# A change to a kernel

A Trainium2 kernel in raw Bass. Each change is traced through the code before it is run; then its result is given, and at the end why.

## The inputs

From the reference program:

~~~python
kernel_name = 'mk_vit_tower_cls_d2_tok_img256_r4_4430fb'
~~~

The reference program's inputs, by name, type and shape:

~~~text
x: float32 [32, 1, 224, 224]
cls_tok: float32 [1, 1, 64]
L0_tok_W: float32 [64, 49]
L0_tok_b: float32 [64]
L0_tok_pos: float32 [1, 1024, 64]
L0_attn_wq: float32 [64, 64]
L0_attn_wk: float32 [64, 64]
L0_attn_wv: float32 [64, 64]
L0_attn_wa: float32 [64, 128]
L0_attn_wg: float32 [64, 64]
L0_attn_wo: float32 [64, 64]
L0_attn_gn_weight: float32 [64]
L0_attn_gn_bias: float32 [64]
L0_attn_bias: float32 [64]
L0_ffn_attention_mask: float32 [8, 1, 1, 1024]
L0_ffn_wr: float32 [64, 1]
L0_ffn_br: float32 [1]
L0_ffn_w1: float32 [64, 256]
L0_ffn_b1: float32 [256]
L0_ffn_w2: float32 [256, 64]
L0_ffn_b2: float32 [64]
L1_attn_W_ih: float32 [64, 64]
L1_attn_W_hh: float32 [64, 64]
L1_attn_b_ih: float32 [64]
L1_attn_b_hh: float32 [64]
L1_ffn_ln1_w: float32 [64]
L1_ffn_ln2_w: float32 [64]
L1_ffn_wq: float32 [64, 64]
L1_ffn_wk: float32 [32, 64]
L1_ffn_wv: float32 [32, 64]
L1_ffn_wo: float32 [64, 64]
L1_ffn_router_w: float32 [8, 64]
L1_ffn_w1: float32 [8, 170, 64]
L1_ffn_w2: float32 [8, 64, 170]
L1_ffn_w3: float32 [8, 170, 64]
~~~

## The kernel

This version passes the check below. Parts that the changes do not touch are left out, as marked.

~~~python
import numpy as np
import concourse.bass as bass
from concourse import mybir
from contextlib import ExitStack
F32 = mybir.dt.float32
BF16 = mybir.dt.bfloat16
ALU = mybir.AluOpType
ACT = mybir.ActivationFunctionType
AX = mybir.AxisListType
B = 32
D = 64
T = 1025
CH = 257
HP = 2 * CH
TP = 2 * HP
PD = 49
KSEL = 511
NH, NKV, HD = 4, 2, 16
TB, NTB = 114, 9
SB, NSB = 128, 8
TC, NTC = 342, 3
TQ = TC * NTC
NE, HID = 8, 170
NTL = -(-NE * HID // 128)
RB = 103
# ... lines 26 to 28 left out
TERMS = [(0, 0), (0, 1), (1, 0), (1, 1), (0, 2), (2, 0)]
NT = len(TERMS)
# ... lines 31 to 35 left out
    def sb(self, ctx, name, shape, dt=F32):
        return ctx.enter_context(self.nc.sbuf_tensor(name, shape, dt))
    def ps(self, ctx, name, shape, dt=F32):
        return ctx.enter_context(self.nc.psum_tensor(name, shape, dt))
    def sem(self, name):
        self.used.append(self.sems.enter_context(self.nc.semaphore(name)))
        return self.used[-1]
# ... lines 43 to 50 left out
def wait_alone(eng, sem, value, passed):
    eng.wait_ge(sem, value)
    eng.sem_inc(passed, 1)
def mm2(nc, out, lhsT, rhs, start=True, stop=True):
    for c in range(2):
        last = nc.tensor.matmul(out[:, c, 0:CH], lhsT, rhs[:, c, :], start=start, stop=stop)
    return last
# ... lines 58 to 74 left out
def embed_phase(nc, P, A, H):
    with ExitStack() as c:
# ... lines 77 to 86 left out
        with nc.Block() as block:
            @block.sync
            def _(sp):
                with sp.Fori(0, B // 2) as j:
# ... lines 91 to 95 left out
            def _(pe):
                pe.sem_inc(patch_free, 2)
                with pe.Fori(0, B // 2) as j:
                    for k in range(2):
# ... lines 100 to 102 left out
                        last = mm2(nc, emb[k], wtok[:], patch[k])
                        last.then_inc(emb_ready, 1)
# ... lines 105 to 107 left out
            def _(dve):
                nc.vector.tensor_scalar(pos[0:64, 1:HP], pos[0:64, 1:HP], tokb[0:64, 0:1], None, ALU.add)
                nc.vector.tensor_scalar(pos[64:128, :], pos[64:128, :], tokb[64:128, 0:1], None,
                                        ALU.add).then_inc(posb_ready, 1)
# ... lines 112 to 114 left out
                with dve.Fori(0, B // 2) as j:
                    for k in range(2):
                        i = 2 * j + k
                        dve.wait_ge(emb_ready, i + 1)
                        nc.vector.tensor_tensor(H[:, i, :, :], emb[k][:, :, 0:CH], pos2,
                                                ALU.add).then_inc(emb_free, 1)
def norm_phase(nc, P, name, cst, src, dst, eps, centre, spill=None):
    with ExitStack() as c:
# ... lines 123 to 130 left out
        with nc.Block() as block:
# ... lines 132 to 137 left out
            def _(pe):
                with pe.Fori(0, B // 2) as j:
# ... lines 140 to 150 left out
            def _(act):
                act.preload_act_table_set("natural_log_exp_and_others")
                act.sem_inc(var_read, 2)
                with act.Fori(0, B // 2) as j:
# ... lines 155 to 161 left out
                    for k in range(2):
                        i = 2 * j + k
                        act.wait_ge(var_ready, i + 1)
                        nc.scalar.activation(lg[k][:], var[k][:, :, 0:CH], ACT.Ln, bias=eps).then_inc(var_read, 1)
# ... lines 166 to 171 left out
            def _(dve):
                dve.sem_inc(normed, 2)
                with dve.Fori(0, B // 2) as j:
                    for k in range(2):
# ... lines 176 to 178 left out
                        nc.vector.tensor_tensor(dst[:, i, :, :], left, rs[k][:], ALU.mult).then_inc(normed, 1)
def gate_phase(nc, P, A, H, XN):
    with ExitStack() as c:
# ... lines 182 to 189 left out
        with nc.Block() as block:
            @block.tensor
            def _(pe):
                pe.wait_ge(wo_scaled, 1)
                with pe.Fori(0, B // 2) as j:
# ... lines 195 to 203 left out
            def _(act):
                act.preload_act_table_set("silu_and_others")
                with act.Fori(0, B // 2) as j:
# ... lines 207 to 211 left out
            def _(dve):
                nc.vector.tensor_scalar(wo[:], wo[:], gnb[:, 0:1], None, ALU.mult).then_inc(wo_scaled, 1)
                dve.sem_inc(y_added, 2)
                with dve.Fori(0, B // 2) as j:
                    for k in range(2):
                        i = 2 * j + k
                        dve.wait_ge(y_ready, i + 1)
                        nc.vector.scalar_tensor_tensor(H[:, i, :, :], y[k][:, :, 0:CH], ab[:, 0:1], H[:, i, :, :],
                                                       ALU.add, ALU.add).then_inc(y_added, 1)
def token_weight_phase(nc, P, A, XN, wr_rows):
    with ExitStack() as c:
# ... lines 223 to 228 left out
        with nc.Block() as block:
            @block.tensor
            def _(pe):
                with pe.Fori(0, B // 2) as j:
# ... lines 233 to 237 left out
            def _(act):
# ... lines 239 to 241 left out
                with act.Fori(0, B // 2) as j:
# ... lines 243 to 249 left out
            def _(sp):
                with sp.Fori(0, B // 2) as j:
# ... lines 252 to 260 left out
def top_phase(nc, P, wr_rows, sel_rows):
    with ExitStack() as c:
        w = P.sb(c, "top_w", [B, TP])
# ... lines 264 to 267 left out
        with nc.Block() as block:
# ... lines 269 to 275 left out
            def _(dve):
# ... lines 277 to 279 left out
                with dve.Fori(0, (KSEL + 1) // 8) as r:
# ... lines 281 to 287 left out
                nc.vector.tensor_tensor(w[:, 0:T], left[:, 0:T], w[:, 0:T], ALU.mult).then_inc(step, 1)
                nc.vector.memset(w[:, T:TP], 0.0).then_inc(step, 1)
def mlp_phase(nc, P, A, H, XN, sel_rows):
    with ExitStack() as c:
# ... lines 292 to 302 left out
        with nc.Block() as block:
            @block.sync
            def _(sp):
                with sp.Fori(0, B // 2) as j:
# ... lines 307 to 314 left out
            def _(pe):
                with pe.Fori(0, B // 2) as j:
# ... lines 317 to 321 left out
                    for k in range(2):
# ... lines 323 to 325 left out
                        for m in range(4):
                            last = mm2(nc, y[k], w2[:, m, :], act_out[k][:, m, :, :], m == 0, m == 3)
                        last.then_inc(y_ready, 1)
            @block.scalar
            def _(act):
                act.preload_act_table_set("gelu_apprx_tanh_and_others")
                act.sem_inc(gelu_ready, 2)
                with act.Fori(0, B // 2) as j:
# ... lines 334 to 340 left out
            def _(pool):
                with pool.Fori(0, B // 2) as j:
                    for k in range(2):
                        i = 2 * j + k
                        nc.gpsimd.tensor_tensor(H[:, i, :, :], H[:, i, :, :], XN[:, i, :, :], op=ALU.add)\
                            .then_inc(r_ready, 1)
            @block.vector
            def _(dve):
                dve.sem_inc(y_read, 2)
                dve.sem_inc(t_ready, 2)
                with dve.Fori(0, B // 2) as j:
                    for k in range(2):
# ... lines 353 to 356 left out
                        nc.vector.scalar_tensor_tensor(tmp[k][:], y[k][:, :, 0:CH], b2[:, 0:1], sel[k][:],
                                                       ALU.add, ALU.mult).then_inc(y_read, 1)
                    for k in range(2):
# ... lines 360 to 362 left out
                        nc.vector.tensor_tensor(H[:, i, :, :], H[:, i, :, :], tmp[k][:], ALU.add).then_inc(t_ready, 1)
                dve.wait_ge(t_ready, B + 2)
def rnn_phase(nc, P, A, H, XN):
    with ExitStack() as c:
# ... lines 367 to 373 left out
        with nc.Block() as block:
            @block.tensor
            def _(pe):
                with pe.Fori(0, B // 2) as j:
# ... lines 378 to 386 left out
            def _(act):
                act.preload_act_table_set("exp_and_others")
                act.wait_ge(bias_ready, 1)
                with act.Fori(0, B // 2) as j:
# ... lines 391 to 398 left out
            def _(dve):
                nc.vector.tensor_tensor(bih[:], bih[:], bhh[:], ALU.add).then_inc(bias_ready, 1)
# ... lines 401 to 403 left out
                with dve.Fori(0, B // 2) as j:
                    for k in range(2):
# ... lines 406 to 408 left out
                        nc.vector.tensor_tensor(H[:, i, :, :], H[:, i, :, :], hid[k][:], ALU.add).then_inc(added, 1)
def qkv_phase(nc, P, A, HN, cst, parts_d, va_d):
    NQK = (NH + NKV) * HD
    with ExitStack() as c:
        wq = P.sb(c, "wqkv", [128, 2, 2, 128])
        ln1 = P.sb(c, "ln1", [128, 1])
        cos, sin = P.sb(c, "cos", [NQK, TP]), P.sb(c, "sin", [NQK, TP])
        qc = [P.sb(c, f"qc{k}", [NQK, TP]) for k in range(2)]
        qs = [P.sb(c, f"qs{k}", [NQK, TP]) for k in range(2)]
        r1 = [P.sb(c, f"r1_{k}", [NQK, TP]) for k in range(2)]
        part = [P.sb(c, f"part{k}", [NQK, 3, TP], BF16) for k in range(2)]
        vt = [P.sb(c, f"vt{k}", [128, TP]) for k in range(2)]
        va = [P.sb(c, f"va{k}", [128, NTB, NH, 32]) for k in range(2)]
# ... lines 422 to 433 left out
        with nc.Block() as block:
            @block.vector
            def _(dve):
                nc.vector.tensor_scalar(wq[:], wq[:], ln1[:, 0:1], None, ALU.mult).then_inc(w_scaled, 1)
                for k in range(2):
                    nc.vector.memset(va[k][:, :, :, HD:32], 1.0).then_inc(ones_set, 1)
                    nc.vector.memset(va[k][:, NTB - 1, :, 0:HD], 0.0).then_inc(ones_set, 1)
# ... lines 441 to 444 left out
                with dve.Fori(0, B // 2) as j:
                    for k in range(2):
                        i = 2 * j + k
                        for h in range(2):
                            for q in range(2):
                                s = slice(HP * h + CH * q, HP * h + CH * q + CH)
                                if q == 0:
# ... lines 452 to 454 left out
                                    last = nc.vector.tensor_tensor(
                                        qc[k][:, HP * h:HP * h + HP].rearrange("p (c n) -> p c n", c=2),
                                        plain[h][0:NQK, :, 0:CH],
                                        cos[:, HP * h:HP * h + HP].rearrange("p (c n) -> p c n", c=2), ALU.mult)
                                    last.then_inc(cos_done, 1)
                                dve.wait_ge(turned_ready, 4 * i + 2 * h + q + 1)
                                nc.vector.tensor_tensor(qs[k][:, s], turned[q][0:NQK, 0:CH], sin[:, s],
                                                        ALU.mult).then_inc(sin_done, 1)
                        dve.wait_ge(v_turned, i + 1)
                        dve.wait_ge(stored[k], 64 * j + 64)
                        vv = vtp[k][:, 0:NSB * 32].rearrange("p (b g d) -> p b g d", b=NSB, g=NKV)
                        for r in range(2):
                            nc.vector.tensor_copy(
                                va[k][:, 0:NSB, r:NH:2, 0:HD], vv)
                            last = nc.vector.tensor_copy(
                                va[k][0:4, NSB, r:NH:2, 0:HD],
                                vtp[k][0:4, NSB * 32:NTB * 32].rearrange("p (g d) -> p g d", g=NKV))
                        last.then_inc(va_done, 1)
                        dve.wait_ge(cos_done, 2 * i + 4)
                        dve.wait_ge(sin_done, 4 * i + 6)
                        nc.vector.tensor_tensor(qc[k][:], qc[k][:], qs[k][:], ALU.add).then_inc(sum_done, 1)
# ... lines 476 to 479 left out
            def _(pe):
                pe.wait_ge(w_scaled, 1)
                with pe.Fori(0, B // 2) as j:
                    for k in range(2):
# ... lines 484 to 494 left out
                        for b in range(NTB):
                            n = min(128, TP - 128 * b)
                            last = nc.tensor.transpose(vtp[k][0:n, 32 * b:32 * b + 32],
                                                       vt[k][96:128, 128 * b:128 * b + n],
                                                       cst["ident"][96:128, 96:128])
                        last.then_inc(v_turned, 1)
            @block.scalar
            def _(act):
                act.sem_inc(v_copied, 2)
                with act.Fori(0, B // 2) as j:
# ... lines 505 to 518 left out
            def _(pool):
                pool.sem_inc(d1_done, 2)
                pool.sem_inc(p3_done, 2)
                with pool.Fori(0, B // 2) as j:
                    for k in range(2):
                        i = 2 * j + k
                        pool.wait_ge(p1_done, i + 1)
                        pool.wait_ge(p3_done, i + 1)
                        nc.gpsimd.tensor_tensor(r1[k][:], qc[k][:], part[k][:, 0, :], op=ALU.subtract)\
                            .then_inc(d1_done, 1)
            @block.sync
            def _(sp):
                for k in range(2):
                    sp.sem_inc(stored[k], 64)
                with sp.Fori(0, B // 2) as j:
                    for k in range(2):
                        i = 2 * j + k
                        sp.wait_ge(va_done, i + 3)
                        sp.dma_start(va_d[bass.ds(i, 1), :, :].rearrange("a p n -> (a p) n"),
                                     va[k][:].rearrange("p b h d -> p (b h d)")).then_inc(stored[k], 16)
                        for m, done in enumerate((p1_done, p2_done, p3_done)):
                            sp.wait_ge(done, i + (3 if m == 2 else 1))
                            sp.dma_start(parts_d[bass.ds(i, 1), m, :, :].rearrange("a p n -> (a p) n"),
                                         part[k][:, m, :]).then_inc(stored[k], 16)
                for k in range(2):
                    sp.wait_ge(stored[k], 64 * (B // 2) + 64)
def load_stacks(sp, parts_d, i, Q, K, arrived):
    for n, (a, b) in enumerate(TERMS):
        sp.dma_start(Q[HD * n:HD * n + HD, :, :],
                     parts_d[bass.ds(i, 1), a, 0:NH * HD, :].rearrange("z (h d) t -> d (z h) t", d=HD))\
            .then_inc(arrived, 16)
        sp.dma_start(K[HD * n:HD * n + HD, :, :],
                     parts_d[bass.ds(i, 1), b, NH * HD:(NH + NKV) * HD, :].rearrange("z (h d) t -> d (z h) t", d=HD))\
            .then_inc(arrived, 16)
def attention_phase(nc, P, A, XN, H, parts_d, va_d, cst):
# ... lines 554 to 561 stand in the diff
        mx = P.sb(c, "mx", [TB, NTB, NH])
        m2 = P.sb(c, "mx2", [TB, 4, NH, 2])
        m3 = P.sb(c, "mx3", [TB, NH * 3])
        nm = P.sb(c, "nm", [TB, 2, NH, NTB])
        nmh = P.sb(c, "nmh", [TB, NH, NTB], BF16)
        nmT = [P.sb(c, f"nmT{k}", [NMX, TB], BF16) for k in range(2)]
        free = H[:].rearrange("p b c n -> p (b c n)")
        at = [0]
        def carve(n):
            at[0] += n
            return free[:, at[0] - n:at[0]]
        V = [carve(NTB * NH * 32).rearrange("p (b n) -> p b n", b=NTB) for _ in range(2)]
        prob = [carve(NH * TC).rearrange("p (h n) -> p h n", h=NH) for _ in range(3)]
        yv, rec, yn, lden = ([carve(TC) for _ in range(2)] for _ in range(4))
        ps = [P.ps(c, f"att_ps{n}", [128, 2, 512]) for n in range(2)]
        mp = [P.ps(c, f"att_mp{n}", [128, 512]) for n in range(2)]
        av = [P.ps(c, f"att_av{n}", [128, 512]) for n in range(2)]
        load_phase(nc, P, [(mask1f[:], A["mask1"]), (mask2f[:], A["mask2"]), (wo[:], A["attn_wo"]),
                           (sel[:], A["attn_sel"])], "att")
        set_up = P.sem("att_set_up")
# ... lines 582 to 598 stand in the diff
            n = 1 if t < 4 else 2 if t < 8 else 3
            w = TB * (t + 1) // n
            units += [(t, h, z, w * z, w) for h in range(NH) for z in range(n)]
        NU = len(units)
        pieces = [(q, s, max(SB * s, TC * q)) for q in range(NTC) for s in range(NSB + 1) if SB * s < TC * (q + 1)]
        NPC = len(pieces)
# ... lines 605 to 611 stand in the diff
                for u in (2 * p, 2 * p + 1):
                    out.append(("s", u))
                    while not last and m < NU and u >= FIRST_M + m * (NEX - 3 - FIRST_M) // NU:
                        out.append(("m", m))
                        m += 1
                    if not last and u == NEX - 3:
                        out.append(("j", 0))
                    if not last and u == NEX - 1:
                        out.append(("t", 0))
                out.append(("w", p - 1))
                for q in range(NTC):
                    if p == ends[q - 1] + 2 if q else p == 1:
                        out.append(("d", q - 1))
                    if p == ends[q - 1] + 4 if q else p == 3:
                        out.append(("o", q - 1))
            if last:
                out += [("w", NPC - 1), ("d", NTC - 1), ("o", NTC - 1)]
            return out
        MAIN, TAIL = steps(False), steps(True)
        slots = {id(x): [e for e in x if e[0] in "sto"] for x in (MAIN, TAIL)}
        assert len(slots[id(MAIN)]) % 2 == 0 and NU % 2 == 0
        def keys(s):
# ... lines 634 to 678 stand in the diff
                    last.then_inc(mscored, 1)
                def turn(slot, x):
                    pe.wait_ge(lo, x + 1)
                    nc.tensor.transpose(slot[0:NMX, 0, 0:TB], nm[:].rearrange("p a h t -> p (a h t)"),
                                        cst["ident"][0:TB, 0:TB]).then_inc(turned, 1)
                def before():
                    pe.wait_ge(stacks_in[0], S_IN)
# ... lines 686 to 692 stand in the diff
                        img = i if n >= 2 else i - 1
                        if kind == "s":
                            pe.wait_ge(expd, NEX * (img + 1) + what + 1)
                        elif kind == "o":
                            pe.wait_ge(o_added, NTC * (img + 1) + what + 1)
                        else:
# ... lines 699 to 710 stand in the diff
                        last.then_inc(scored, 1)
                    def weigh(p):
                        v = V[b] if p >= 0 else V[1 - b]
                        q, s, t0 = pieces[p]
                        x = (NTC * b + (q if p >= 0 else -1)) % 2
                        w, m = TC * (q + 1) - t0, keys(s)
                        if s == 0:
                            pe.wait_ge(rec_done, NTC * i + q + 1)
                        wait_alone(pe, expd, NEX * (i + 1) + 2 * p + 2, passed)
                        for h in range(NH):
                            last = nc.tensor.matmul(av[x][32 * h:32 * h + 32, t0 - TC * q:TC],
                                                    v[0:m, s, 32 * h:32 * h + 32],
                                                    prob[p % 3][0:m, h, 0:w], start=(s == 0), stop=(p % NPC in ends))
                        last.then_inc(summed, 1)
                    def denominators(q):
                        x = (NTC * b + q) % 2
                        pe.wait_ge(y_copied, NTC * i + q + 1)
                        nc.tensor.matmul(av[x][:, 0:TC], sel[:], yv[x], start=True, stop=True).then_inc(den_ready, 1)
                    def project(slot, q):
                        x, t0 = (NTC * b + q) % 2, TC * (q % NTC)
                        pe.wait_ge(y_normed, NTC * i + q + 3)
                        for hf in range(2):
                            a, e = max(t0, HP * hf), min(t0 + TC, HP * hf + HP)
                            if a < e:
# ... lines 735 to 741 stand in the diff
                        if first and kind in "wdo" and what < 0:
                            n += kind == "o"
                            continue
                        if kind in "sto":
                            slot_free(n)
                            slot = ps[n % 2]
                            n += 1
                        if kind == "s":
# ... lines 750 to 757 stand in the diff
                            weigh(what)
                        elif kind == "d":
                            denominators(what)
                        elif kind == "o":
                            project(slot, what)
                image.eng = pe
                every_image(image, before)
# ... lines 765 to 787 stand in the diff
                every_image(image, lambda: act.sem_inc(expd, NEX))
            @block.vector
            def _(dve):
                def reduce(n, x):
                    t, h, z, s, w = units[n]
                    dve.wait_ge(mscored, NU * x + n + 1)
                    if t < 4:
                        out = mx[:, t, h:h + 1]
                    elif t < 8:
                        out = m2[:, t - 4, h, z:z + 1]
                    else:
                        out = m3[:, 3 * h + z:3 * h + z + 1]
                    nc.vector.tensor_reduce(out, mp[n % 2][0:TB, 0:w], axis=AX.X, op=ALU.max).then_inc(reduced, 1)
                def join(x):
                    dve.wait_ge(reduced, NU * x + NU)
                    nc.vector.tensor_reduce(mx[:, 4:8, :], m2[:], axis=AX.X, op=ALU.max).then_inc(joined, 1)
                    nc.vector.tensor_reduce(mx[:, 8, :], m3[:].rearrange("p (h c) -> p h c", c=3),
                                            axis=AX.X, op=ALU.max).then_inc(joined, 1)
                    dve.wait_ge(joined, 2 * x + 2)
                    mT = mx[:].rearrange("p t h -> p h t")
                    nc.vector.tensor_scalar(nmh[:], mT, -1.0, None, ALU.mult).then_inc(hi, 1)
                    dve.wait_ge(hi, 2 * x + 1)
                    nc.vector.tensor_copy(nm[:, 0, :, :], nmh[:]).then_inc(hi, 1)
                    nc.vector.scalar_tensor_tensor(nm[:, 1, :, :], mT, -1.0, nmh[:], ALU.mult, ALU.subtract)\
                        .then_inc(lo, 1)
                def copy_turned(slot, x, b):
                    dve.wait_ge(turned, x + 1)
                    nc.vector.tensor_copy(nmT[b][:], slot[0:NMX, 0, 0:TB]).then_inc(nm_copied, 1)
                def before():
                    dve.sem_inc(summed, 3)
                    dve.sem_inc(rec_done, 2)
                    dve.sem_inc(y_normed, 2)
                    dve.sem_inc(o_added, NTC)
                    for n in range(NU):
# ... lines 822 to 828 stand in the diff
                        n += kind in "sto"
                        if first and kind in "wdo" and what < 0:
                            continue
                        if kind == "m":
                            reduce(what, i + 1)
                        elif kind == "j":
                            join(i + 1)
                        elif kind == "t":
                            copy_turned(slot, i + 1, 1 - b)
                        elif kind == "w" and what % NPC in ends:
                            q = pieces[what][0] if what >= 0 else -1
                            x = (NTC * b + q) % 2
                            dve.wait_ge(summed, NPC * i + what + 1 + 3)
                            dve.wait_ge(y_normed, NTC * i + q + 1)
                            nc.vector.tensor_copy(yv[x], av[x][:, 0:TC]).then_inc(y_copied, 1)
# ... lines 844 to 850 stand in the diff
                            flatx = XN[:, img, :, :].rearrange("p c n -> p (c n)")
                            for hf in range(2):
                                a, e = max(t0, HP * hf), min(t0 + TC, HP * hf + HP)
                                if a < e:
                                    r, cs = slice(64 * hf, 64 * hf + 64), slice(a - HP * hf, e - HP * hf)
                                    last = nc.vector.tensor_tensor(flatx[r, cs], flatx[r, cs],
                                                                   slot[r, 0, a - t0:e - t0], ALU.add)
                            last.then_inc(o_added, 1)
                image.eng = dve
                every_image(image, before)
                dve.wait_ge(o_added, NTC * B + NTC)
def router_phase(nc, P, A, FL, cst, we_d):
    E2 = 2 * NE
    NB_ = 5
    with ExitStack() as c:
        rw, ln2 = P.sb(c, "rw", [128, E2]), P.sb(c, "ln2r", [128, 1])
        lg = [P.sb(c, f"lg{k}", [E2, NB_ * RB]) for k in range(2)]
        LT = P.sb(c, "LT", [RB, B, NB_ * E2])
        load_phase(nc, P, [(rw[:], A["rw"]), (ln2[:], A["ln2"])], "router")
        w_scaled, lg_ready, lg_copied, turned, lt_copied = (P.sem(f"rt_{x}") for x in
                                                            ("w_scaled", "lg_ready", "lg_copied", "turned", "lt_copied"))
        passed = P.sem("rt_passed")
        with ExitStack() as cc:
            lp = [P.ps(cc, f"rt_lp{k}", [E2, 2, 512]) for k in range(2)]
            tp = [P.ps(cc, f"rt_tp{k}", [RB, 512]) for k in range(2)]
            with nc.Block() as block:
                @block.vector
                def _(dve):
                    nc.vector.tensor_scalar(rw[:], rw[:], ln2[:, 0:1], None, ALU.mult).then_inc(w_scaled, 1)
# ... lines 880 to 882 left out
                    with dve.Fori(0, B // 2) as j:
# ... lines 884 to 890 left out
                def _(pe):
                    pe.wait_ge(w_scaled, 1)
                    with pe.Fori(0, B // 2) as j:
# ... lines 894 to 897 left out
                        for k in range(2):
# ... lines 899 to 901 left out
                            for b in range(NB_):
                                last = nc.tensor.transpose(tp[k][:, E2 * b:E2 * b + E2], lg[k][:, RB * b:RB * b + RB],
                                                           cst["ident"][0:E2, 0:E2])
                            last.then_inc(turned, 1)
                @block.scalar
                def _(act):
                    with act.Fori(0, B // 2) as j:
# ... lines 909 to 913 left out
        with ExitStack() as cc:
# ... lines 915 to 925 left out
            with nc.Block() as block:
# ... lines 927 to 932 left out
                def _(dve):
# ... lines 934 to 943 left out
                    then(v.tensor_reduce(den[:], pr, axis=AX.X, op=ALU.add))
                    then(v.reciprocal(den[:], den[:]))
                    then(v.tensor_tensor(pr, pr, wide(den), ALU.mult))
                    for r in range(2):
                        then(v.tensor_reduce(top[r][:], pr, axis=AX.X, op=ALU.max))
                        then(v.tensor_tensor(work[:], pr, wide(top[r]), ALU.is_equal))
                        then(v.tensor_tensor(work[:], work[:], rk, ALU.mult))
                        then(v.tensor_reduce(m[:], work[:], axis=AX.X, op=ALU.max))
                        then(v.tensor_tensor(hot[r][:], work[:], wide(m), ALU.is_equal))
                        if r == 0:
                            then(v.scalar_tensor_tensor(pr, hot[0][:], -2.0, pr, ALU.mult, ALU.add))
                    then(v.tensor_tensor(den[:], top[0][:], top[1][:], ALU.add))
                    then(v.tensor_scalar(den[:], den[:], 1e-9, None, ALU.add))
                    then(v.reciprocal(den[:], den[:]))
                    for r in range(2):
                        then(v.tensor_tensor(top[r][:], top[r][:], den[:], ALU.mult))
                        then(v.tensor_tensor(hot[r][:], hot[r][:], wide(top[r]), ALU.mult))
                    then(v.tensor_tensor(pr, hot[0][:], hot[1][:], ALU.add))
        with ExitStack() as cc:
# ... lines 963 to 970 left out
            with nc.Block() as block:
                @block.scalar
                def _(act):
                    with act.Fori(0, B // 2) as j:
# ... lines 975 to 979 left out
                def _(pe):
                    with pe.Fori(0, B // 2) as j:
# ... lines 982 to 986 left out
                def _(dve):
                    dve.sem_inc(copied, 2)
                    with dve.Fori(0, B // 2) as j:
# ... lines 990 to 1003 left out
def expert_phase(nc, P, A, XN, FL, h4_d, we_d, out_d):
    with ExitStack() as c:
# ... lines 1006 to 1009 left out
        with ExitStack() as cc:
            raw = [P.sb(cc, f"ex_raw{n}", [128, NTL * 128]) for n in range(2)]
            rest = P.sb(cc, "ex_rest", [128, NTL * 128])
            third = P.sb(cc, "ex_third", [128, NTL * 128], BF16)
# ... lines 1014 to 1017 left out
            with nc.Block() as block:
                @block.vector
                def _(dve):
                    nc.vector.tensor_copy(spread[:], spread32[:]).then_inc(spread_cast, 1)
                    for n in range(2):
                        nc.vector.tensor_scalar(raw[n][:], raw[n][:], ln2[:, 0:1], None, ALU.mult).then_inc(w_scaled, 1)
                    dve.wait_ge(w_scaled, 2)
                    n = 0
                    for w, r in zip(ws, raw):
                        n = cut(nc, w_cut, dve, r[:], w[:, 0, :], rest[:], w[:, 1, :], third[:], n)
                        nc.vector.tensor_copy(w[0:64, 2, :], third[0:64, :])
# ... lines 1029 to 1033 left out
        xs = [P.sb(c, f"ex_xs{n}", [128, 2, TP], BF16) for n in range(2)]
        we = [P.sb(c, f"ex_we{n}", [3 * NE, TP], BF16) for n in range(2)]
# ... lines 1036 to 1050 left out
        with nc.Block() as block:
            @block.gpsimd
            def _(pool):
                for k in range(2):
                    pool.sem_inc(xs_ready[k], NLD)
                with pool.Fori(0, B // 2) as j:
                    for k in range(2):
# ... lines 1058 to 1070 left out
                        nc.gpsimd.tensor_tensor(h4c, XN[:, i, :, :], h4c, op=ALU.add).then_inc(r_ready, 1)
            @block.sync
            def _(sp):
                with sp.Fori(0, B // 2) as j:
# ... lines 1075 to 1089 left out
            def _(pe):
                pe.sem_inc(image_read, 2)
                with pe.Fori(0, B // 2) as j:
                    for k in range(2):
                        i = 2 * j + k
                        pe.wait_ge(xs_ready[k], NLD * j + 2 * NLD)
                        def three(out, w, t, h):
                            for q in range(2):
                                s = HP * h + CH * q
                                for m in range(3):
                                    last = nc.tensor.matmul(out[:, q, 0:CH], w[:, m, 128 * t:128 * t + 128],
                                                            xs[k][:, m // 2, s:s + CH], start=m == 0, stop=m == 2)
                            return last
                        def second(t, q):
# ... lines 1104 to 1107 left out
                            for h in range(2):
                                last = nc.tensor.matmul(y[64 * h:64 * h + 64, q, 0:CH], w2[:, t, :],
                                                        hu[2 * (t % 2) + h][:, q, :], start=t == 0, stop=t == NTL - 1)
                            if q == 1:
                                last.then_inc(down, 1)
                        for t in range(NTL):
                            for h in range(2):
# ... lines 1115 to 1120 left out
                                for q in range(2):
                                    last = nc.tensor.matmul(wp[:, q, 0:CH], spread[:, 128 * t:128 * t + 128],
                                                            we[k][:, HP * h + CH * q:HP * h + CH * q + CH],
                                                            start=True, stop=True)
                                last.then_inc(w_ready, 1)
# ... lines 1126 to 1132 left out
            def _(act):
# ... lines 1134 to 1137 left out
                with act.Fori(0, B // 2) as j:
# ... lines 1139 to 1149 left out
            def _(dve):
# ... lines 1151 to 1153 left out
                dve.sem_inc(down, 2)
                with dve.Fori(0, B // 2) as j:
                    for k in range(2):
                        i = 2 * j + k
                        for u in range(NU):
                            n = NU * i + u
                            t, h = u // 2, u % 2
                            buf = hu[2 * (t % 2) + h]
                            dve.wait_ge(silu_done, n + 2)
                            dve.wait_ge(u_ready, n + 1)
                            if h == 0:
                                dve.wait_ge(down, NTL * i + t + 1)
                            nc.vector.tensor_tensor(buf[:], sl[u % 2][:], up[:, :, 0:CH], ALU.mult).then_inc(gated, 1)
                            dve.wait_ge(gated, n + 3)
                            dve.wait_ge(w_ready, n + 1)
                            nc.vector.tensor_tensor(buf[:], buf[:], wp[:, :, 0:CH], ALU.mult).then_inc(weighted, 1)
                        dve.wait_ge(down, NTL * i + NTL + 2)
                        dve.wait_ge(r_ready, i + 1)
                        h4c = h4[k][:].rearrange("p (c n) -> p c n", c=2)
                        nc.vector.tensor_tensor(h4c, h4c, y[:, :, 0:CH], ALU.add).then_inc(y_read, 1)
def build(nc, A, out_d):
    with ExitStack() as ctx:
        P = Place(nc)
        H = P.sb(ctx, "H", [128, B, 2, CH])
        XN = P.sb(ctx, "XN", [128, B, 2, CH])
        ident, centre, average = (P.sb(ctx, n, [128, 128]) for n in ("ident", "centre", "average"))
        ident16 = P.sb(ctx, "ident16", [128, 128], BF16)
        cst = {"ident": ident, "centre": centre[:], "average": average[:], "ident16": ident16[:]}
        def dram(name, shape, dt=F32):
# ... lines 1183 to 1189 stand in the diff
        ident_cast = P.sem("ident_cast")
        with nc.Block() as block:
            @block.vector
            def _(dve):
                nc.vector.tensor_copy(ident16[:], ident[:]).then_inc(ident_cast, 1)
        embed_phase(nc, P, A, H)
        P.clear()
        norm_phase(nc, P, "n1", cst, H, XN, 1e-5, True)
        P.clear()
        gate_phase(nc, P, A, H, XN)
        P.clear()
        norm_phase(nc, P, "n2", cst, H, XN, 1e-5, True)
        P.clear()
        token_weight_phase(nc, P, A, XN, wr_rows)
        P.clear()
        top_phase(nc, P, wr_rows, sel_rows)
        P.clear()
        mlp_phase(nc, P, A, H, XN, sel_rows)
        P.clear()
        norm_phase(nc, P, "n3", cst, H, XN, 1e-5, True)
        P.clear()
        rnn_phase(nc, P, A, H, XN)
        P.clear()
        norm_phase(nc, P, "n4", cst, H, XN, 1e-5, True, spill=h4_d)
        P.clear()
        norm_phase(nc, P, "n5", cst, XN, H, 1e-6, False)
        P.clear()
        qkv_phase(nc, P, A, H, cst, parts_d, va_d)
        P.clear()
        attention_phase(nc, P, A, XN, H, parts_d, va_d, cst)
# ... lines 1220 to 1231 left out
def layouts(x):
# ... lines 1233 to 1238 left out
    z = np.zeros((PD, B, TP), np.float32)
# ... lines 1240 to 1242 left out
    z = np.zeros((D, TP), np.float32)
# ... lines 1244 to 1259 left out
    turn = np.concatenate([np.roll(np.arange(HD), -HD // 2) + HD * h for h in range(8)])
# ... lines 1261 to 1266 left out
    z = np.zeros((NH, 32, D), np.float32)
    z[:, 0:HD] = wo.reshape(NH, HD, D)
# ... lines 1269 to 1278 left out
def tables():
# ... lines 1280 to 1283 left out
    inv = 1.0 / 10000.0 ** (np.arange(0, HD, 2, dtype=np.float32) / HD)
    ang = np.outer(np.arange(TP, dtype=np.float32), inv)
    ang = np.concatenate([ang, ang], -1).T
    sign = np.where(np.arange(HD) < HD // 2, -1.0, 1.0).astype(np.float32)[:, None]
    r["cos"] = np.tile(np.cos(ang), (NH + NKV, 1)).astype(np.float32)
    r["sin"] = np.tile(np.sin(ang) * sign, (NH + NKV, 1)).astype(np.float32)
    a = np.arange(128)
    r["mask1"] = np.where(a[None, :TB] > a[:TB, None], NEG, 0.0).astype(np.float32)
    r["mask2"] = np.where(a[:, None] > a[None, :], NEG, 0.0).astype(np.float32)
    z = np.zeros((128, 128), np.float32)
    for h in range(NH):
        z[32 * h + HD, 32 * h:32 * h + 32] = 1.0
# ... lines 1296 to 1302 left out
def kernel(**inputs):
# ... lines 1304 to 1312 left out
    o = r.results[0]["out_0"].reshape(2, D, B, HP).transpose(2, 0, 3, 1).reshape(B, TP, D)
    return np.ascontiguousarray(o[:, :T])
~~~

## The check

Each version is built for the chip and then run in the instruction-level simulator with its race detector on. The run must end, and the outputs must be finite and agree with the reference within bounds. A version can fail by a data race, a semaphore race, a deadlock, NaN or inf, wrong values, a read of memory that it has not written, or a refusal by the build. The simulator fills memory that was never written with NaN and refuses most reads of bytes that still belong to an earlier tile.

## Change 1, to the kernel above

~~~diff
--- before.py
+++ after.py
@@ -554,8 +554,8 @@
     NR = HD * NT + 2
     NMX = 2 * NH * NTB
     with ExitStack() as c:
-        Q = [P.sb(c, f"aq{k}", [NR, NH, TP], BF16) for k in range(2)]
-        K = [P.sb(c, f"ak{k}", [NR, NKV, TP], BF16) for k in range(2)]
+        Q = [P.sb(c, f"aq{k}", [NR, NH, TP], BF16) for k in range(3)]
+        K = [P.sb(c, f"ak{k}", [NR, NKV, TP], BF16) for k in range(3)]
         mask1, mask2 = P.sb(c, "mask1", [TB, TB], BF16), P.sb(c, "mask2", [128, 128], BF16)
         mask1f, mask2f = P.sb(c, "mask1f", [TB, TB]), P.sb(c, "mask2f", [128, 128])
         wo, sel = P.sb(c, "attn_wo", [128, D]), P.sb(c, "attn_sel", [128, 128])
@@ -582,17 +582,17 @@
         with nc.Block() as block:
             @block.vector
             def _(dve):
-                for k in range(2):
+                for k in range(3):
                     nc.vector.memset(K[k][HD * NT:NR, :, :], 1.0).then_inc(set_up, 1)
                 nc.vector.tensor_copy(mask1[:], mask1f[:]).then_inc(set_up, 1)
                 nc.vector.tensor_copy(mask2[:], mask2f[:]).then_inc(set_up, 1)
-        stacks_in = [P.sem(f"att_stacks_in{k}") for k in range(2)]
+        stacks_in = [P.sem(f"att_stacks_in{k}") for k in range(3)]
         rest_in = [P.sem(f"att_rest_in{k}") for k in range(2)]
         scored, expd, summed = P.sem("att_scored"), P.sem("att_exp"), P.sem("att_summed")
         mscored, reduced, joined = P.sem("att_mscored"), P.sem("att_reduced"), P.sem("att_joined")
         hi, lo, turned, nm_copied = (P.sem(f"att_{x}") for x in ("hi", "lo", "turned", "nm_copied"))
         y_copied, den_ready, rec_done, y_normed = (P.sem(f"att_{x}") for x in ("y_copied", "den_ready", "rec_done", "y_normed"))
-        rec_ready = P.sem("att_rec_ready")
+        ln_done, rec_ready, newton = (P.sem(f"att_{x}") for x in ("ln_done", "rec_ready", "newton"))
         o_ready, o_added, passed = P.sem("att_o_ready"), P.sem("att_o_added"), P.sem("att_passed")
         units = []
         for t in range(NTB):
@@ -605,7 +605,7 @@
         NEX = 2 * NPC
         ends = [max(p for p in range(NPC) if pieces[p][0] == q) for q in range(NTC)]
         S_IN, R_IN = 16 * 2 * NT, 16 * (2 * NH + 1)
-        FIRST_M = 6
+        FIRST_M = 1
         def steps(last):
             out, m = [], 0
             for p in range(NPC):
@@ -634,45 +634,46 @@
             return SB if s < NSB else 1
         def every_image(run, before):
             before()
-            run(0, 0, 0, MAIN, True)
-            with run.eng.Fori(0, B // 2 - 1) as j:
-                run(2 * j + 1, 1, j, MAIN, False)
-                run(2 * j + 2, 0, j + 1, MAIN, False)
-            run(B - 1, 1, B // 2 - 1, TAIL, False)
+            run(0, 0, 0, 0, 0, MAIN, True)
+            with run.eng.Fori(0, (B - 2) // 6) as j:
+                for z in range(1, 7):
+                    run(6 * j + z, z % 2, 3 * j + z // 2, z % 3, 2 * j + z // 3, MAIN, False)
+            run(B - 1, (B - 1) % 2, (B - 1) // 2, (B - 1) % 3, (B - 1) // 3, TAIL, False)
         with nc.Block() as block:
             @block.sync
             def _(sp):
-                def load(x, b):
-                    load_stacks(sp, parts_d, x, Q[b], K[b], stacks_in[b])
+                def load(x, g):
+                    load_stacks(sp, parts_d, x, Q[g], K[g], stacks_in[g])
+                def rows(x, b, g):
                     sp.dma_start(V[b].rearrange("p b n -> p (b n)"),
                                  va_d[bass.ds(x, 1), :, :].rearrange("a p n -> (a p) n")).then_inc(rest_in[b], 16)
-                def rows(x, b):
                     sp.wait_ge(nm_copied, x + 1)
                     for a in range(2):
                         for h in range(NH):
                             r = NTB * (NH * a + h)
-                            sp.dma_start(Q[b][HD * NT + a:HD * NT + a + 1, h, 0:TB * NTB].rearrange("p (t n) -> p t n", n=TB),
+                            sp.dma_start(Q[g][HD * NT + a:HD * NT + a + 1, h, 0:TB * NTB].rearrange("p (t n) -> p t n", n=TB),
                                          nmT[b][r:r + NTB, :]).then_inc(rest_in[b], 16)
                 load(0, 0)
-                rows(0, 0)
                 load(1, 1)
-                rows(1, 1)
-                with sp.Fori(0, B // 2 - 1) as j:
-                    for b in range(2):
-                        x = 2 * j + 2 + b
+                rows(0, 0, 0)
+                load(2, 2)
+                rows(1, 1, 1)
+                with sp.Fori(0, (B - 2) // 6) as j:
+                    for z in range(6):
+                        x = 6 * j + z + 2
                         sp.wait_ge(summed, NPC * (x - 1) + 3)
-                        load(x, b)
-                        rows(x, b)
+                        load(x + 1, z % 3)
+                        rows(x, z % 2, (z + 2) % 3)
             @block.tensor
             def _(pe):
-                def top_unit(n, x, b, wait):
+                def top_unit(n, x, g, wait):
                     t, h, z, s, w = units[n]
                     slot = mp[n % 2]
                     if wait:
                         pe.wait_ge(reduced, NU * x + n - 1)
                     edge = s + w == TB * (t + 1)
-                    last = nc.tensor.matmul(slot[0:TB, 0:w], Q[b][0:HD * NT, h, TB * t:TB * t + TB],
-                                            K[b][0:HD * NT, h // 2, s:s + w], start=True, stop=not edge)
+                    last = nc.tensor.matmul(slot[0:TB, 0:w], Q[g][0:HD * NT, h, TB * t:TB * t + TB],
+                                            K[g][0:HD * NT, h // 2, s:s + w], start=True, stop=not edge)
                     if edge:
                         last = nc.tensor.matmul(slot[0:TB, w - TB:w], cst["ident16"][0:TB, 0:TB],
                                                 mask1[:], start=False, stop=True)
@@ -686,7 +687,7 @@
                     for n in range(NU):
                         top_unit(n, 0, 0, n >= 2)
                     turn(ps[1], 0)
-                def image(i, b, half, order, first):
+                def image(i, b, half, g, third, order, first):
                     mine = slots[id(order)]
                     def slot_free(n):
                         kind, what = mine[n - 2] if n >= 2 else slots[id(MAIN)][n - 2]
@@ -699,12 +700,12 @@
                             pe.wait_ge(nm_copied, img + 2)
                     def score(slot, u):
                         q, s, t0 = pieces[u // 2]
-                        g, w, m = u % 2, TC * (q + 1) - t0, keys(s)
+                        kv, w, m = u % 2, TC * (q + 1) - t0, keys(s)
                         for z in range(2):
                             a, e = t0 - SB * s, min(SB, TC * (q + 1) - SB * s)
                             edge = a < SB and s < NSB
-                            last = nc.tensor.matmul(slot[0:m, z, 0:w], K[b][:, g, SB * s:SB * s + m],
-                                                    Q[b][:, 2 * g + z, t0:t0 + w], start=True, stop=not edge)
+                            last = nc.tensor.matmul(slot[0:m, z, 0:w], K[g][:, kv, SB * s:SB * s + m],
+                                                    Q[g][:, 2 * kv + z, t0:t0 + w], start=True, stop=not edge)
                             if edge:
                                 last = nc.tensor.matmul(slot[0:m, z, 0:e - a], cst["ident16"], mask2[:, a:e],
                                                         start=False, stop=True)
@@ -735,7 +736,7 @@
                                 last = nc.tensor.matmul(slot[64 * hf:64 * hf + 64, 0, a - t0:e - t0],
                                                         wo[:], yn[x][:, a - t0:e - t0], start=True, stop=True)
                         last.then_inc(o_ready, 1)
-                    pe.wait_ge(stacks_in[b], S_IN * half + S_IN)
+                    pe.wait_ge(stacks_in[g], S_IN * third + S_IN)
                     pe.wait_ge(rest_in[b], R_IN * half + R_IN)
                     n = 0
                     for kind, what in order:
@@ -750,8 +751,8 @@
                             score(slot, what)
                         elif kind == "m":
                             if what == 0:
-                                pe.wait_ge(stacks_in[1 - b], S_IN * (half + b) + S_IN)
-                            top_unit(what, i + 1, 1 - b, True)
+                                pe.wait_ge(stacks_in[(g + 1) % 3], S_IN * (third + (g == 2)) + S_IN)
+                            top_unit(what, i + 1, (g + 1) % 3, True)
                         elif kind == "t":
                             turn(slot, i + 1)
                         elif kind == "w":
@@ -765,23 +766,23 @@
             @block.scalar
             def _(act):
                 act.preload_act_table_set("natural_log_exp_and_others")
-                def image(i, b, half, order, first):
+                def image(i, b, half, g, third, order, first):
                     n = 0
                     for kind, u in order:
                         if kind == "d" and not (first and u < 0):
                             x = (NTC * b + u) % 2
                             act.wait_ge(den_ready, NTC * i + u + 1)
-                            nc.scalar.activation(lden[x], av[x][:, 0:TC], ACT.Ln).then_inc(rec_done, 1)
-                            act.wait_ge(rec_done, NTC * i + u + 3)
+                            nc.scalar.activation(lden[x], av[x][:, 0:TC], ACT.Ln).then_inc(ln_done, 1)
+                            act.wait_ge(ln_done, NTC * i + u + 1)
                             act.wait_ge(y_normed, NTC * i + u + 1)
                             nc.scalar.activation(rec[x], lden[x], ACT.Exp, scale=-1.0).then_inc(rec_ready, 1)
                         if kind == "s":
                             q, s, t0 = pieces[u // 2]
-                            g, w, m = u % 2, TC * (q + 1) - t0, keys(s)
+                            kv, w, m = u % 2, TC * (q + 1) - t0, keys(s)
                             act.wait_ge(scored, NEX * i + u + 1)
-                            if g == 0:
+                            if kv == 0:
                                 act.wait_ge(summed, NPC * i + u // 2 + 1)
-                            nc.scalar.activation(prob[(u // 2) % 3][0:m, 2 * g:2 * g + 2, 0:w],
+                            nc.scalar.activation(prob[(u // 2) % 3][0:m, 2 * kv:2 * kv + 2, 0:w],
                                                  ps[n % 2][0:m, :, 0:w], ACT.Exp, scale=0.25).then_inc(expd, 1)
                         n += kind in "sto"
                 image.eng = act
@@ -822,7 +823,7 @@
                         reduce(n, 0)
                     join(0)
                     copy_turned(ps[1], 0, 0)
-                def image(i, b, half, order, first):
+                def image(i, b, half, g, third, order, first):
                     n = 0
                     for kind, what in order:
                         slot = ps[n % 2]
@@ -844,7 +845,13 @@
                         elif kind == "d":
                             x = (NTC * b + what) % 2
                             dve.wait_ge(rec_ready, NTC * i + what + 1)
-                            nc.vector.tensor_tensor(yn[x], yv[x], rec[x], ALU.mult).then_inc(y_normed, 1)
+                            nc.vector.tensor_tensor(lden[x], rec[x], av[x][:, 0:TC], ALU.mult).then_inc(rec_done, 1)
+                            dve.wait_ge(rec_done, NTC * i + what + 3)
+                            nc.vector.scalar_tensor_tensor(rec[x], lden[x], -2.0, rec[x], ALU.add, ALU.mult)\
+                                .then_inc(newton, 1)
+                            dve.wait_ge(newton, NTC * i + what + 1)
+                            nc.vector.scalar_tensor_tensor(yn[x], rec[x], -1.0, yv[x], ALU.mult, ALU.mult)\
+                                .then_inc(y_normed, 1)
                         elif kind == "o":
                             dve.wait_ge(o_ready, NTC * i + what + 1)
                             img, t0 = (i if what >= 0 else i - 1), TC * (what % NTC)
@@ -1183,7 +1190,7 @@
             return nc.dram_tensor(name, shape, dt, kind="Internal").ap()
         wr_rows, sel_rows = dram("wr_rows", [B, 2, HP]), dram("sel_rows", [B, 2, HP])
         h4_d = dram("h4_d", [128, B * HP])
-        parts_d = dram("parts_d", [B, 3, (NH + NKV) * HD, TP], BF16)
+        parts_d = dram("parts_d", [B + 1, 3, (NH + NKV) * HD, TP], BF16)
         va_d = dram("va_d", [B, 128, NTB * NH * 32])
         we_d = dram("we_d", [3, 2 * NE, B, 5 * RB], BF16)
         load_phase(nc, P, [(ident[:], A["ident"]), (centre[:], A["centre"]), (average[:], A["average"])], "common")
~~~

### Trace

1. Hunks in order.
- `Q`, `K`: three SBUF stacks in place of two; the memset of the ones rows of `K` covers three; `set_up` gets 5 increments, not 4.
- `stacks_in` becomes three semaphores; `ln_done` and `newton` are new.
- `FIRST_M` goes from 6 to 1: the "m" steps start at `u = 1`.
- `every_image`: loop of 5 trips of 6 images; passes `g = i % 3` and `third = i // 3`.
- SP: `load` takes `g`; the `V` load moves into `rows`; the loop issues `load(x + 1, z % 3)` and `rows(x, z % 2, (z + 2) % 3)`.
- PE: `top_unit` and `score` index `Q[g]`, `K[g]`; the waits on `stacks_in` use `g`, `third`.
- ACT: Ln increments `ln_done`, not `rec_done`.
- DVE "d": a Newton step that reads `av[x]`, writes `lden[x]`, `rec[x]`, `yn[x]`, increments `rec_done`, `newton`, `y_normed`.
- `parts_d`: first dimension `B + 1` = 33.

2. Constants. `NR` = 98, `S_IN` = 192, `R_IN` = 144. `pieces`: q = 0 has s = 0..2, q = 1 has s = 0..5, q = 2 has s = 0..8, so `NPC` = 18, `NEX` = 36, `ends` = [2, 8, 17]. `NU` = 4·(4 + 8 + 3) = 60.

3. Image loop. Images 1..30 run in the loop, 0 before, 31 as `TAIL`. For i = 6j + z: `half` = 3j + z//2 = i//2, `g` = z % 3 = i % 3, `third` = 2j + z//3 = i//3. Image 31 gets b = 1, half = 15, g = 1, third = 10. The indices agree with the names.

4. SP slots. x = 6j + z + 2 runs 2..31. `load(x + 1, z % 3)`: (x + 1) % 3 = z % 3. `rows` uses (z + 2) % 3 = x % 3 and z % 2 = x % 2. Trip j = 0, z = 0 loads image 3 into stack 0; j = 2, z = 3 loads image 18 into stack 0; j = 4, z = 5 has x = 31 and runs `load(32, 2)`.

5. Who writes `parts_d[32]`? `qkv_phase` stores `parts_d[bass.ds(i, 1), m, :, :]` with i = 2j + k, j < 16, so i reaches 31. `parts_d` is `kind="Internal"`, and the diff adds no other store. The access is in bounds because of `B + 1`, yet `load_stacks(sp, parts_d, 32, Q[2], K[2], stacks_in[2])` issues 12 DMAs that read an image nothing wrote. This occurs on every schedule that reaches the last trip.

6. Do those bytes reach compute? The data lands in `Q[2][0:96]` and `K[2][0:96]`. The last user of stack 2 is image 29. Image 30 has g = 0 and its "m" steps read stack 1. Image 31 runs `TAIL`, where `not last` removes every "m" step, and `score` reads stack 1. No matmul reads stack 2 afterwards, so the NaN fill does not enter an output. What remains is the read of unwritten DRAM itself.

7. Who waits for that load? `stacks_in[2]` is last awaited in image 29 at 192·9 + 192 = 1920, for images 2, 5, ..., 29. The load of image 32 raises it to 2112 and no printed wait in the phase asks for that value. The body of `clear` and of `load_phase` is left out. In time, the whole of image 31 lies between the issue and the block's end.

8. Overwrite of a stack. `load(x + 1)` replaces image x − 2 after `sp.wait_ge(summed, NPC * (x - 1) + 3)`. With 3 preset, this means 18(x − 1) weighs, all of images 0..x − 2; x = 2 waits for 21. The last weigh of image x − 2 is ("w", −1) in image x − 1, and the Trainium skill, "PSUM — Partial Sum Buffer", states that matmuls complete in program order, so every score of x − 2 has finished. The same wait frees `V[x % 2]`, whose load follows it at the head of `rows`.

9. Counts on `stacks_in`. Image i waits 192·(i//3 + 1) on g. The "m" wait for image i + 1 is 192·(third + (g == 2) + 1): i = 0 gives 192 on stack 1, i = 2 gives 384 on stack 0, i = 30 gives 2112 on stack 1 (images 1, 4, ..., 31: 11 loads). Can two loads share a semaphore in flight? Load 3 waits for `summed` 21, after PE passed 192 on stack 0. `rest_in[b]` still receives 1 + 8 DMAs, 144, per image, and the next set follows the `summed` wait.

10. A cycle from the new order? `rows(1, 1, 1)` waits `nm_copied` 2, made in image 0, which needs stack 1, loaded earlier. For x, SP needs ("w", −1) of image x − 1, at p = 0; `rows(x)` then waits `nm_copied` x + 1 from "t" of image x − 1. The "m" step at u = 1 of image i needs load i + 1, issued in trip x = i before `rows(i)`. It is always issued in time. The threshold 1 + m·32//60 reaches 32 at m = 59, before "j" at u = 33. The first `top_unit` waits `reduced` 60x − 1, supplied by the previous image's reduces. DVE order follows the same list, so no wait points forward.

11. Newton step. `rec_done` has 2 preset and one increment per "d", now from DVE. `weigh` with s = 0 waits 3i + q + 1, the "d" two chunks back, whose read of `av[x]` is the incrementing instruction; ACT's Ln read precedes it through `ln_done` and `rec_ready`. For i = 0, q = 2 the value 3 comes from ("d", 0) at p = 4, ahead of weigh 9. ACT's next write of `lden[x]`, two chunks later, follows `den_ready`, hence that chunk's weigh, hence `rec_done` of the DVE write; the later DVE read of `lden[x]` finishes before `y_normed`, which the `yv[x]` copy awaits at 3i + q + 1 before `y_copied` and `den_ready`. `rec[x]` is guarded by `act.wait_ge(y_normed, ...)`. Each DVE read-after-write has its wait on `rec_done` or `newton`. Each instruction takes at most one PSUM input. The arithmetic is (d·r − 2)·r·(−1)·yv = r(2 − d·r)·yv, a correct refinement.

12. Space per partition. `H` and `XN` take 65792 bytes each, 131584. A stack takes 8224 + 4112 = 12336, three take 37008. Constants take 1792, masks, `wo`, `sel` about 2200, the max tiles about 1300. The total is near 174000 bytes, well under the 208 KiB that the Trainium skill, "SBUF — State Buffer", gives as usable. No printed line waits on `set_up`.

13. Weighing. Slots, counts, the Newton step and space close. One fault comes from `load(32, 2)`. The read of `parts_d[32]`, never written, is certain and happens at the start of image 30's successor trip, before the phase ends. If the DMA merely carried the NaN fill into an unused stack, a pass would follow. The read of unwritten memory is the forecast.

Verdict before the run: it reads memory that it has not written, or goes out of bounds (chance of passing: 33 in 100).

### Result

The version produced NaN or inf.

~~~text
NonfiniteError: parts_d has 65792 nan elements, 100%
~~~

## Trying a fix

Step 5 found it: 65792 = 16 · 4 · 1028 is the element count of one `Q` load, and 100% NaN fits the wholly unwritten `parts_d[32]` of `load(32, 2)`. The repair tried drops that load but keeps `rows(31, 1, 1)`, so SP's last trip is peeled.

~~~diff
--- before.py
+++ after.py
@@ -659,10 +659,14 @@
                 load(2, 2)
                 rows(1, 1, 1)
-                with sp.Fori(0, (B - 2) // 6) as j:
+                def trip(j, final):
                     for z in range(6):
                         x = 6 * j + z + 2
                         sp.wait_ge(summed, NPC * (x - 1) + 3)
-                        load(x + 1, z % 3)
+                        if not (final and z == 5):
+                            load(x + 1, z % 3)
                         rows(x, z % 2, (z + 2) % 3)
+                with sp.Fori(0, (B - 2) // 6 - 1) as j:
+                    trip(j, False)
+                trip((B - 2) // 6 - 1, True)
             @block.tensor
             def _(pe):
@@ -1191,5 +1195,5 @@
         wr_rows, sel_rows = dram("wr_rows", [B, 2, HP]), dram("sel_rows", [B, 2, HP])
         h4_d = dram("h4_d", [128, B * HP])
-        parts_d = dram("parts_d", [B + 1, 3, (NH + NKV) * HD, TP], BF16)
+        parts_d = dram("parts_d", [B, 3, (NH + NKV) * HD, TP], BF16)
         va_d = dram("va_d", [B, 128, NTB * NH * 32])
         we_d = dram("we_d", [3, 2 * NE, B, 5 * RB], BF16)
~~~

Four looped trips and the peeled one load images 3 to 31 and fill rows for 2 to 31, so every load reads a written image and PE awaits each: `stacks_in[2]` ends at 1920. With image 32 gone, `parts_d` fits `B` again. The peeled trip uses plain integers, as `load(0, 0)` does. The remaining risk is a second fault in the Newton step or the earlier "m" steps, whose counts hold when followed in order. Chance of passing: 88 in 100.

The patched version passed the check.

The run confirms that dropping the load of image 32 cures the fault and uncovers no second one; the patched version was not run on a chip. No order is added, and three stacks, early loads and the Newton step all stay. The only price is that SP's last trip is written out after the loop. Returning `parts_d` to `B` images was not tested alone. Pointing that load at a stored image would also avoid the unwritten bytes.

## Why change 1 failed

The deciding rule is the check's own: memory that was never written holds NaN. As the message shows, the simulator tests the source of a DMA for it, whether or not any compute reads the copy. Before the change `load(x, b)` ran with x up to 31, so every load named an image that `qkv_phase` stores.

By the code, no matmul reads stack 2 after image 29, so only the checker objects to the read.

The trace in hindsight. The cause was right, the reported form was not: step 13 forecast a refused "read of unwritten memory", while the simulator reported the NaN fill of those bytes as a non-finite value. Steps 4 and 5 decided it. One figure is false: step 12 gives the max tiles "about 1300" bytes, but they sum to 144 + 128 + 48 + 288 + 72 + 456 = 1136. The result settles step 13's doubt: the DMA is stopped although its data goes unused. Step 7 stays untested; the patched version has no such load.

To carry over. When a prefetch moves one image further ahead, run the last trip of the loading loop and check that its index names an image that an earlier phase stores. A scratch tensor enlarged by one only keeps that read in bounds, and the simulator reports the NaN it finds there even when the copy is never used.
